# A change to a kernel

A Trainium2 kernel in Tile. Each change is traced through the code before it is run; then its result is given, and at the end why.

## The inputs

From the reference program:

~~~python
kernel_name = 'mk_conv_seq_d4_conv_nchw512_2cd87b'
~~~

The reference program's inputs, by name, type and shape:

~~~text
x: float32 [4, 512, 32, 32]
L0_conv_Wp: float32 [1536, 512]
L0_conv_bp: float32 [1536]
L0_conv_Wo: float32 [512, 512]
L0_conv_bo: float32 [512]
L1_conv_wq: float32 [64, 512]
L1_conv_bq: float32 [64]
L1_conv_wk: float32 [64, 512]
L1_conv_bk: float32 [64]
L1_conv_wv: float32 [512, 512]
L1_conv_bv: float32 [512]
L1_conv_gamma: float32 [1]
L2_conv_norm_w: float32 [512]
L2_conv_w_qkv: float32 [1536, 512]
L2_conv_b_qkv: float32 [1536]
L2_conv_w_proj: float32 [512, 512]
L2_conv_b_proj: float32 [512]
L3_conv_norm_w: float32 [512]
L3_conv_norm_b: float32 [512]
L3_conv_qkv_w: float32 [1536, 512]
L3_conv_qkv_b: float32 [1536]
L3_conv_proj_w: float32 [512, 512]
L3_conv_proj_b: float32 [512]
~~~

## The kernel

This version passes the check below. Parts that the changes do not touch are left out, as marked.

~~~python
# ... lines 1 to 3 stand in the diff
import concourse.bass as bass
import concourse.tile as tile
from concourse import mybir
from concourse._compat import with_exitstack
from concourse.bass_utils import run_bass_kernel_spmd
from concourse.masks import make_identity
F32 = mybir.dt.float32
AF = mybir.ActivationFunctionType
ALU = mybir.AluOpType
AX = mybir.AxisListType
P = 128
B = 4
C = 512
S = 1024
NC = C // P
NT = S // P
TB = 512
NTB = S // TB
QT = TB // P
M = 64
GROUP = 16
LIMIT = 1e18
COLS = [
    ("bqkv0", 12),
    ("bo0", 4),
    ("nw2", 4),
    ("bqkv2", 12),
    ("bo2", 4),
    ("nw3", 4),
    ("nb3", 4),
    ("bqkv3", 12),
    ("bo3", 4),
]
COL = {}
for _name, _n in COLS:
    COL[_name] = sum(n for _, n in COLS[: len(COL)])
NCOLS = sum(n for _, n in COLS)
@with_exitstack
def general_path(ctx: ExitStack, tc: tile.TileContext, d: dict, out: bass.AP):
    nc = tc.nc
    const = ctx.enter_context(tc.tile_pool(name="const", bufs=1))
    xpool = ctx.enter_context(tc.tile_pool(name="xpool", bufs=1))
    wpool = ctx.enter_context(tc.tile_pool(name="wpool", bufs=1))
    work = ctx.enter_context(tc.tile_pool(name="work", bufs=1))
    small = ctx.enter_context(tc.tile_pool(name="small", bufs=4))
    PSUM = bass.MemoryType.PSUM
    ps_acc = ctx.enter_context(tc.tile_pool(name="ps_acc", bufs=2, space=PSUM))
    ps_sc = ctx.enter_context(tc.tile_pool(name="ps_sc", bufs=2, space=PSUM))
    ps_tr = ctx.enter_context(tc.tile_pool(name="ps_tr", bufs=2, space=PSUM))
    def acc_tile():
        return ps_acc.tile([P, TB], F32, tag="acc", name="acc")
    def load_wqkv(src, split=False):
        t = wpool.tile([P, NC, 3 * C], F32, tag="wqkv", name="wqkv")
        v = src.rearrange("(c p) o -> p c o", p=P)
        if split:
            return t, v
        nc.sync.dma_start(t, v)
        return t
    def load_wo(src):
        t = wpool.tile([P, NC, C], F32, tag="wo", name="wo")
        nc.sync.dma_start(t, src.rearrange("(c p) o -> p c o", p=P))
        return t
    xs = [xpool.tile([P, NC, S], F32, tag=f"x{b}", name=f"x{b}") for b in range(B)]
    xin = d["x"].rearrange("b (c p) s -> b p c s", p=P)
    xout = out.rearrange("b (c p) s -> b p c s", p=P)
    cols = const.tile([P, NCOLS], F32, name="cols")
    nc.sync.dma_start(cols, d["cols"])
    wqkv, wview = load_wqkv(d["wqkv0"], split=True)
# ... lines 72 to 74 left out
    wo = load_wo(d["wo0"])
    for b in range(1, B):
        nc.sync.dma_start(xs[b], xin[b])
    wqk1 = work.tile([P, NC, 2 * M], F32, tag="xn", bufs=2, name="wqk1")
    nc.sync.dma_start(wqk1, d["wqk1"].rearrange("(c p) o -> p c o", p=P))
    wv1 = work.tile([P, NC, C], F32, tag="xn", bufs=2, name="wv1")
    nc.sync.dma_start(wv1, d["wv1"].rearrange("(c p) o -> p c o", p=P))
    bq1 = const.tile([M, 1], F32, name="bq1")
    nc.sync.dma_start(bq1, d["bq1"])
    bk1 = const.tile([P, M], F32, name="bk1")
    nc.sync.dma_start(bk1, d["bk1"].partition_broadcast(P))
    gamma = const.tile([P, 1], F32, name="gamma")
    nc.sync.dma_start(gamma, d["gamma"].partition_broadcast(P))
    ident = const.tile([P, P], F32, name="ident")
    make_identity(nc, ident)
    ones = const.tile([P, P], F32, name="ones")
# ... lines 91 to 93 left out
    gmat = const.tile([P, P // GROUP, GROUP], F32, name="gmat")
# ... lines 95 to 103 left out
    def col(name, c, p0=0, p1=P):
        return cols[p0:p1, COL[name] + c : COL[name] + c + 1]
# ... lines 106 to 109 left out
        for tb in range(NTB):
# ... lines 111 to 140 left out
        nk = max(1, hd // P)
        x = xs[b]
        items = [(qb, h, t) for qb in range(NTB) for h in range(heads) for t in range(QT)]
        probs, pts, ots = {}, {}, {}
# ... lines 145 to 152 left out
            ps = ps_sc.tile([P, S], F32, tag="sc", name="sc")
# ... lines 154 to 174 left out
                    work.tile([P, NT // 2, TB], F32, tag="pt", bufs=3, name="pt") for _ in range(2)
# ... lines 176 to 189 left out
                ots[qb] = work.tile([P, NC, TB], F32, tag="ot", name="ot")
# ... lines 191 to 204 left out
        def project_out(qb):
            ot = ots.pop(qb)
            for o in range(NC):
                ps = acc_tile()
                for c in range(NC):
                    nc.tensor.matmul(
                        ps, lhsT=wo[:, c, bass.ts(o, P)], rhs=ot[:, c, :],
                        start=(c == 0), stop=(c == NC - 1),
                    )
                xv = x[:, o, bass.ts(qb, TB)]
                nc.vector.scalar_tensor_tensor(xv, ps, col(bo, o), xv, ALU.add, ALU.add)
                if last:
                    nc.sync.dma_start(xout[b, :, o, bass.ts(qb, TB)], xv)
# ... lines 218 to 234 left out
    def attention_layer(wqkv, wo, bias, bo, heads, norm=None, after_qkv=None, last=False):
        scale = float(C // heads) ** -0.5
        steps = NTB * heads * QT
        ready = {}
        def normed(b, tb):
            ready[b, tb] = norm(b, tb)
        if norm is not None:
            for tb in range(NTB):
                normed(0, tb)
        for b in range(B):
            if norm is None:
                src = lambda tb: xs[b][:, :, bass.ts(tb, TB)]
            else:
                src = lambda tb: ready.pop((b, tb))
            q, k, v = project_qkv(wqkv, bias, scale, src)
            hooks = {}
            if norm is not None and b + 1 < B:
                for tb in range(NTB):
                    hooks[steps // 2 + tb * steps // 4] = lambda tb=tb: normed(b + 1, tb)
            if b == B - 1 and after_qkv is not None:
                after_qkv()
            attention(b, q, k, v, heads, bias, wo, bo, hooks, last)
    attention_layer(wqkv, wo, "bqkv0", "bo0", heads=8)
    wqkv = load_wqkv(d["wqkv2"])
    wo = load_wo(d["wo2"])
    bv1 = work.tile([P, C], F32, tag="pr", bufs=2, name="bv1")
    nc.sync.dma_start(bv1, d["bv1"].partition_broadcast(P))
    def softplus(z, e, u, l):
        nc.vector.scalar_tensor_tensor(e, z, -1.0, z, ALU.mult, ALU.min)
        nc.scalar.activation(e, e, AF.Exp)
        nc.vector.tensor_scalar(u, e, 1.0, None, ALU.add)
        nc.scalar.activation(l, u, AF.Ln)
        nc.vector.scalar_tensor_tensor(u, u, 1.0, e, ALU.subtract, ALU.subtract)
        nc.vector.tensor_tensor(l, l, u, ALU.subtract)
        nc.vector.scalar_tensor_tensor(z, z, 0.0, l, ALU.max, ALU.add)
    def linear_attention(b):
        x = xs[b]
        qbuf = work.tile([P, NC, S], F32, tag="q", name="qbuf")
        qf = qbuf[:M, 0, :]
        for tb in range(NTB):
# ... lines 275 to 282 left out
        kbuf = work.tile([P, 4, NT, M], F32, tag="k", name="kbuf")
        kf = kbuf[:, 0]
        ps = acc_tile()
# ... lines 286 to 303 left out
        gate = small.tile([P, NC], F32, tag="gate", name="gate")
        gsum = small.tile([P, NC], F32, tag="gsum", name="gsum")
# ... lines 306 to 309 left out
        kv = work.tile([M, C], F32, tag="pt", bufs=3, name="kv")
        ps = acc_tile()
# ... lines 312 to 316 left out
        ksum = small.tile([M, M], F32, tag="ksum", bufs=2, name="ksum")
        ps = acc_tile()
# ... lines 319 to 323 left out
        for tb in range(NTB):
# ... lines 325 to 327 left out
            rd = work.tile([M, TB], F32, tag="pt", bufs=3, name="rd")
            nc.vector.reciprocal(rd, ps[:M, :])
            nc.vector.tensor_tensor(qv, qv, rd, ALU.mult)
            for o in range(NC):
                ps = acc_tile()
                nc.tensor.matmul(ps, lhsT=kv[:, bass.ts(o, P)], rhs=qv, start=True, stop=True)
                xv = x[:, o, bass.ts(tb, TB)]
# ... lines 335 to 339 left out
    def layer_norm(b, tb):
        x = xs[b][:, :, bass.ts(tb, TB)]
        xn = work.tile([P, NC, TB], F32, tag="xn", bufs=2, name="ln")
        mean = acc_tile()
        for c in range(NC):
            nc.tensor.matmul(mean, lhsT=ones, rhs=x[:, c, :], start=(c == 0), stop=(c == NC - 1))
        for c in range(NC):
            nc.vector.scalar_tensor_tensor(
                xn[:, c, :], mean, -1.0 / C, x[:, c, :], ALU.mult, ALU.add
            )
        var = acc_tile()
        for c in range(NC):
            sq = work.tile([P, TB], F32, tag="sq", bufs=2, name="sq")
            nc.scalar.activation(sq, xn[:, c, :], AF.Square)
            nc.tensor.matmul(var, lhsT=ones, rhs=sq, start=(c == 0), stop=(c == NC - 1))
        rstd = work.tile([P, TB], F32, tag="sq", bufs=2, name="rstd")
        nc.scalar.activation(rstd, var, AF.Sqrt, bias=eps, scale=1.0 / C)
        nc.vector.reciprocal(rstd, rstd)
        for c in range(NC):
            nc.vector.scalar_tensor_tensor(
                xn[:, c, :], xn[:, c, :], col("nw2", c), rstd, ALU.mult, ALU.mult
            )
        return xn
    wqkv3 = []
    attention_layer(
        wqkv, wo, "bqkv2", "bo2", heads=1, norm=layer_norm,
        after_qkv=lambda: wqkv3.append(load_wqkv(d["wqkv3"])),
    )
    affine = {}
    def group_norm(b, tb):
        x = xs[b]
        if tb == 0:
            stats = small.tile([P, NC, NTB, nc.vector.BN_STATS_DIM], F32, tag="st", bufs=1, name="st")
            mv = small.tile([P, NC, 2], F32, tag="mv", bufs=1, name="mv")
            for c in range(NC):
                for t in range(NTB):
                    nc.vector.bn_stats(stats[:, c, t, :], x[:, c, bass.ts(t, TB)])
                nc.vector.bn_aggr(mv[:, c, :], stats[:, c, :, :].rearrange("p t s -> p (t s)"))
            g = gmat.rearrange("p a b -> p (a b)")
            ps = acc_tile()
            nc.tensor.matmul(
                ps[:, : 2 * NC], lhsT=g, rhs=mv.rearrange("p c s -> p (c s)"), start=True, stop=True
            )
            gs = small.tile([P, NC, 2], F32, tag="gs", bufs=1, name="gs")
            nc.vector.tensor_copy(gs.rearrange("p c s -> p (c s)"), ps[:, : 2 * NC])
            gm, gv = gs[:, :, 0], gs[:, :, 1]
            dm = small.tile([P, NC], F32, tag="dm", bufs=1, name="dm")
            nc.vector.tensor_tensor(dm, mv[:, :, 0], gm, ALU.subtract)
            nc.vector.tensor_tensor(dm, dm, dm, ALU.mult)
            ps = acc_tile()
            nc.tensor.matmul(ps[:, :NC], lhsT=g, rhs=dm, start=True, stop=True)
            a = small.tile([P, NC], F32, tag="ga", bufs=2, name="ga")
            sh = small.tile([P, NC], F32, tag="gb", bufs=2, name="gb")
            nc.vector.tensor_tensor(a, ps[:, :NC], gv, ALU.add)
            nc.scalar.activation(a, a, AF.Sqrt, bias=eps)
            nc.vector.reciprocal(a, a)
            nc.vector.tensor_tensor(a, a, cols[:, COL["nw3"] : COL["nw3"] + NC], ALU.mult)
            nc.vector.tensor_tensor(sh, gm, a, ALU.mult)
            nc.vector.tensor_tensor(sh, cols[:, COL["nb3"] : COL["nb3"] + NC], sh, ALU.subtract)
            affine[b] = a, sh
        a, sh = affine[b]
        xn = work.tile([P, NC, TB], F32, tag="xn", bufs=2, name="gn")
        for c in range(NC):
            nc.vector.tensor_scalar(
                xn[:, c, :], x[:, c, bass.ts(tb, TB)], a[:, c : c + 1], sh[:, c : c + 1],
                ALU.mult, ALU.add,
            )
        return xn
    wo = load_wo(d["wo3"])
    attention_layer(wqkv3[0], wo, "bqkv3", "bo3", heads=4, norm=group_norm, last=True)
@with_exitstack
def plain_path(ctx: ExitStack, tc: tile.TileContext, d: dict, out: bass.AP, count):
    nc = tc.nc
    const = ctx.enter_context(tc.tile_pool(name="const", bufs=1))
# ... lines 414 to 431 stand in the diff
        nc.sync.dma_start(t, src.rearrange("(c p) o -> p c o", p=P))
        return t
    def load_bv(src):
        t = wpool.tile([P, C], F32, tag="bv", name="bv")
        nc.sync.dma_start(t, src.partition_broadcast(P))
        return t
    xs = [xpool.tile([P, NC, S], F32, tag=f"x{b}", name=f"x{b}") for b in range(B)]
    xin = d["x"].rearrange("b (c p) s -> b p c s", p=P)
# ... lines 440 to 469 stand in the diff
        out=gmat, in_=gmat, pattern=[[-GROUP, P // GROUP], [0, GROUP]],
        compare_op=ALU.is_ge, fill=0.0, base=0, channel_multiplier=1,
    )
    nc.gpsimd.affine_select(
        out=gmat, in_=gmat, pattern=[[GROUP, P // GROUP], [0, GROUP]],
        compare_op=ALU.is_ge, fill=0.0, base=GROUP - 1, channel_multiplier=-1,
# ... lines 476 to 487 stand in the diff
        v = work.tile([P, NT, C], F32, tag="v", name="v")
        for tb in range(NTB):
# ... lines 490 to 500 stand in the diff
                    )
                else:
# ... lines 503 to 520 stand in the diff
        x = xs[b]
        groups = NC // nk
        nsteps = NT if pair else NT // 2
        steps = [
            (qb, g, i) for qb in range(NTB) for g in range(groups) for i in range(nsteps)
        ]
# ... lines 527 to 547 stand in the diff
                nc.vector.tensor_tensor(acc, acc, pt, ALU.add)
            if i == nsteps - 1 and not pair:
                nc.vector.tensor_tensor(acc[:, 0, :], acc[:, 0, :], acc[:, 1, :], ALU.add)
        def values(n):
            qb, g, i = steps[n]
            pt = pts.pop(n)
            if i == 0:
                outs[qb, g] = [acc_tile() for _ in range(nk)]
            for s in range(2):
                j = i if pair else 2 * i + s
                first, final = j == 0, j == NT - 1
                for m, ps in enumerate(outs[qb, g]):
                    c0 = (g * nk + m) * P
                    if pair:
                        ps = ps[s * hd : (s + 1) * hd, :]
                        lhsT = v[:, j, c0 + s * hd : c0 + (s + 1) * hd]
                    else:
                        lhsT = v[:, j, c0 : c0 + P]
# ... lines 566 to 572 stand in the diff
                        ps[s * hd : (s + 1) * hd, :], lhsT=ones[:, :hd], rhs=acc[:, s, :],
                        start=True, stop=True,
# ... lines 575 to 602 stand in the diff
                    nc.sync.dma_start(xout[b, :, o, bass.ts(qb, TB)], xv)
        per = 2 if pair else 1
        parts = []
        for m in range(0, len(steps) + 2, per):
            for n in range(m, m + per):
                if n < len(steps):
                    scores(n)
            for n in range(m, m + per):
                if n >= 2:
                    values(n - 2)
                    qb, g, i = steps[n - 2]
# ... lines 614 to 658 stand in the diff
        nc.vector.tensor_scalar(u, e, 1.0, None, ALU.add)
        nc.scalar.activation(l, u, AF.Ln)
        nc.vector.scalar_tensor_tensor(u, u, 1.0, e, ALU.subtract, ALU.subtract)
        nc.vector.tensor_tensor(l, l, u, ALU.subtract)
# ... lines 663 to 768 stand in the diff
            mv = small.tile([P, NC, 2], F32, tag="mv", bufs=1, name="mv")
            for c in range(NC):
# ... lines 771 to 816 stand in the diff
    flag = ctx.enter_context(tc.tile_pool(name="flag", bufs=1))
    count = flag.tile([1, 1], mybir.dt.int32, name="count")
    plain_path(tc, d, out, count)
    good = nc.values_load(count, min_val=0, max_val=P)
    with tc.If(good < P):
        general_path(tc, d, out)
def kernel(**inputs):
    f = {n: np.asarray(a) for n, a in inputs.items()}
    t = lambda a: np.ascontiguousarray(a.T)
    by_part = lambda a: a.reshape(8, 3, 64, -1).transpose(1, 0, 2, 3).reshape(1536, -1)
    vectors = [
# ... lines 828 to 830 left out
        f["L2_conv_b_qkv"],
# ... lines 832 to 837 left out
    arrays = {
        "x": np.ascontiguousarray(f["x"].reshape(B, C, S)),
        "cols": t(np.concatenate(vectors).reshape(NCOLS, P)),
        "wqkv0": t(by_part(f["L0_conv_Wp"])),
        "wo0": t(f["L0_conv_Wo"]),
        "wqk1": t(np.concatenate([f["L1_conv_wq"], f["L1_conv_wk"]])),
        "wv1": t(f["L1_conv_wv"]),
        "bq1": np.ascontiguousarray(f["L1_conv_bq"].reshape(M, 1)),
        "bk1": np.ascontiguousarray(f["L1_conv_bk"]),
        "bv1": np.ascontiguousarray(f["L1_conv_bv"]),
        "gamma": np.ascontiguousarray(f["L1_conv_gamma"]),
        "wqkv2": t(f["L2_conv_w_qkv"]),
# ... lines 850 to 857 stand in the diff
    d = {
        n: nc.dram_tensor(f"in_{n}", a.shape, mybir.dt.from_np(a.dtype), kind="ExternalInput").ap()
        for n, a in arrays.items()
    }
    out = nc.dram_tensor("out_0", (B, C, S), F32, kind="ExternalOutput").ap()
    with tile.TileContext(nc) as tc:
        conv_seq(tc, d, out)
    r = run_bass_kernel_spmd(nc, [{f"in_{n}": a for n, a in arrays.items()}], core_ids=[0])
    return np.asarray(r.results[0]["out_0"]).reshape(B, C, 32, 32)
~~~

## The check

Each version is built for the chip and then run in the instruction-level simulator with its race detector on. The run must end, and the outputs must be finite and agree with the reference within bounds. A version can fail by a data race, a semaphore race, a deadlock, NaN or inf, wrong values, a read of memory that it has not written, or a refusal by the build. The simulator fills memory that was never written with NaN and refuses most reads of bytes that still belong to an earlier tile. Tile gives a tile its slot at its first write; tiles of one tag take their slots in the order in which the code first writes them, while other ready work may be reordered; a deadlock over slots is found when the kernel is built.

## Change 1, to the kernel above

~~~diff
--- before.py
+++ after.py
@@ -1,3 +1,4 @@
+import itertools
 from contextlib import ExitStack
 import numpy as np
 import concourse.bacc as bacc
@@ -414,18 +415,25 @@
     xpool = ctx.enter_context(tc.tile_pool(name="xpool", bufs=1))
     wpool = ctx.enter_context(tc.tile_pool(name="wpool", bufs=1))
     work = ctx.enter_context(tc.tile_pool(name="work", bufs=1))
-    small = ctx.enter_context(tc.tile_pool(name="small", bufs=4))
+    small = ctx.enter_context(tc.tile_pool(name="small", bufs=2))
     PSUM = bass.MemoryType.PSUM
     ps_acc = ctx.enter_context(tc.tile_pool(name="ps_acc", bufs=4, space=PSUM))
     ps_sc = ctx.enter_context(tc.tile_pool(name="ps_sc", bufs=2, space=PSUM))
     def acc_tile():
         return ps_acc.tile([P, TB], F32, tag="acc", name="acc")
-    def load_wqkv(src, split=False):
+    def two_tile(name):
+        return ps_sc.tile([P, 2, TB], F32, tag="sc", name=name)
+    def row_tile(name):
+        return work.tile([P, TB], F32, tag="row", bufs=3, name=name)
+    def pt_tile(name):
+        return work.tile([P, 2, TB], F32, tag="pt", bufs=4, name=name)
+    def sum_tile(name):
+        return work.tile([P, 2, TB], F32, tag="sum", bufs=2, name=name)
+    def chunks_tile(tag, name, bufs=1):
+        return work.tile([P, NC, TB], F32, tag=tag, bufs=bufs, name=name)
+    def load_wqkv(src):
         t = wpool.tile([P, NC, 3 * C], F32, tag="wqkv", name="wqkv")
-        v = src.rearrange("(c p) o -> p c o", p=P)
-        if split:
-            return t, v
-        nc.sync.dma_start(t, v)
+        nc.sync.dma_start(t, src.rearrange("(c p) o -> p c o", p=P))
         return t
     def load_wo(src):
         t = wpool.tile([P, NC, C], F32, tag="wo", name="wo")
@@ -440,30 +448,37 @@
     xout = out.rearrange("b (c p) s -> b p c s", p=P)
     cols = const.tile([P, NCOLS], F32, name="cols")
     nc.sync.dma_start(cols, d["cols"])
-    wqkv, wview = load_wqkv(d["wqkv0"], split=True)
+    wqkv0 = wpool.tile([P, NC, 3 * C], F32, tag="wqkv", name="wqkv")
+    wview = d["wqkv0"].rearrange("(c p) o -> p c o", p=P)
     for c in range(NC):
         nc.sync.dma_start(xs[0][:, c, :], xin[0, :, c, :])
-        nc.sync.dma_start(wqkv[:, c, :], wview[:, c, :])
-    bv = load_bv(d["bv0"])
-    wo = load_wo(d["wo0"])
+        nc.sync.dma_start(wqkv0[:, c, :], wview[:, c, :])
+    bv0 = load_bv(d["bv0"])
+    wo0 = load_wo(d["wo0"])
     for b in range(1, B):
         nc.sync.dma_start(xs[b], xin[b])
-    wqk1 = work.tile([P, NC, 2 * M], F32, tag="xn", bufs=2, name="wqk1")
+    wv1 = chunks_tile("xn", "wv1", 2)
+    nc.sync.dma_start(wv1, d["wv1"].rearrange("(c p) o -> p c o", p=P))
+    block1 = chunks_tile("xn", "block1", 2)
+    wqk1 = block1[:, 0, :].rearrange("p (c o) -> p c o", c=NC)
     nc.sync.dma_start(wqk1, d["wqk1"].rearrange("(c p) o -> p c o", p=P))
-    wv1 = work.tile([P, NC, C], F32, tag="xn", bufs=2, name="wv1")
-    nc.sync.dma_start(wv1, d["wv1"].rearrange("(c p) o -> p c o", p=P))
-    bq1 = const.tile([M, 1], F32, name="bq1")
-    nc.sync.dma_start(bq1, d["bq1"])
-    bk1 = const.tile([P, M], F32, name="bk1")
-    nc.sync.dma_start(bk1, d["bk1"].partition_broadcast(P))
+    feat = block1[:, 1:3, :].rearrange("p a s -> p (a s)")
+    kv = block1[:M, 3, :]
+    bv1 = const.tile([M, C], F32, name="bv1")
+    nc.sync.dma_start(bv1, d["bv1"].partition_broadcast(M))
+    bqk1 = const.tile([P, 1], F32, name="bqk1")
+    nc.sync.dma_start(bqk1, d["bqk1"])
     gamma = const.tile([P, 1], F32, name="gamma")
     nc.sync.dma_start(gamma, d["gamma"].partition_broadcast(P))
+    ident = const.tile([P, P], F32, name="ident")
+    make_identity(nc, ident)
     ones = const.tile([P, P], F32, name="ones")
     nc.vector.memset(ones, 1.0)
     eps = const.tile([P, 1], F32, name="eps")
     nc.vector.memset(eps, 1e-5)
-    top = const.tile([P, TB], F32, name="top")
-    nc.vector.memset(top, 0.0)
+    UNITS = B * NTB * (NC + 1 + NC)
+    tops = const.tile([P, 2, UNITS], F32, name="tops")
+    unit = itertools.count()
     gmat = const.tile([P, P // GROUP, GROUP], F32, name="gmat")
     nc.vector.memset(gmat, 1.0 / GROUP)
     nc.gpsimd.affine_select(
@@ -476,12 +491,24 @@
     )
     def col(name, c, p0=0, p1=P):
         return cols[p0:p1, COL[name] + c : COL[name] + c + 1]
-    later = []
+    def product(ps, lhs, rhs):
+        for c in range(NC):
+            nc.tensor.matmul(ps, lhsT=lhs(c), rhs=rhs(c), start=(c == 0), stop=(c == NC - 1))
+    later, pieces = [], []
     def tick():
         for item in later:
             item[0] -= 1
         while later and later[0][0] <= 0:
             later.pop(0)[1]()
+    def slot():
+        tick()
+        if pieces:
+            pieces.pop(0)()
+    def flush():
+        while later:
+            later.pop(0)[1]()
+        while pieces:
+            pieces.pop(0)()
     def project_qkv(wqkv, bv, bias, scale, src):
         q = work.tile([P, NC, S], F32, tag="q", name="q")
         k = work.tile([P, NC, S], F32, tag="k", name="k")
@@ -490,11 +517,7 @@
             xb = src(tb)
             for o in range(2 * NC):
                 ps = acc_tile()
-                for c in range(NC):
-                    nc.tensor.matmul(
-                        ps, lhsT=wqkv[:, c, bass.ts(o, P)], rhs=xb[:, c, :],
-                        start=(c == 0), stop=(c == NC - 1),
-                    )
+                product(ps, lambda c: wqkv[:, c, bass.ts(o, P)], lambda c: xb[:, c, :])
                 if o < NC:
                     nc.vector.tensor_scalar(
                         q[:, o, bass.ts(tb, TB)], ps, col(bias, o), scale, ALU.add, ALU.mult
@@ -503,18 +526,16 @@
                     nc.scalar.activation(
                         k[:, o - NC, bass.ts(tb, TB)], ps, AF.Identity, bias=col(bias, o)
                     )
-                tick()
+                slot()
             for t in range(QT):
                 ps = acc_tile()
-                for c in range(NC):
-                    nc.tensor.matmul(
-                        ps, lhsT=xb[:, c, bass.ts(t, P)], rhs=wqkv[:, c, 2 * C : 3 * C],
-                        start=(c == 0), stop=(c == NC - 1),
-                    )
+                product(
+                    ps, lambda c: xb[:, c, bass.ts(t, P)], lambda c: wqkv[:, c, 2 * C : 3 * C]
+                )
                 nc.vector.tensor_tensor(v[:, tb * QT + t, :], ps, bv, ALU.add)
-                tick()
+                slot()
         return q, k, v
-    def attention(b, q, k, v, heads, wo, bo, hooks, last):
+    def attention(b, q, key, v, heads, wo, bo, hooks={}, last=False):
         hd = C // heads
         nk = max(1, hd // P)
         pair = hd < P
@@ -527,21 +548,21 @@
         pts, accs, outs, ots = {}, {}, {}, {}
         def scores(n):
             qb, g, i = steps[n]
-            ps = ps_sc.tile([P, 2, TB], F32, tag="sc", name="sc")
+            ps = two_tile("sc")
             for s in range(2):
                 p0, p1 = (s * hd, (s + 1) * hd) if pair else (0, P)
                 j = i if pair else 2 * i + s
                 for m in range(nk):
                     c = g * nk + m
                     nc.tensor.matmul(
-                        ps[:, s, :], lhsT=k[p0:p1, c, bass.ts(j, P)],
-                        rhs=q[p0:p1, c, bass.ts(qb, TB)], start=(m == 0), stop=(m == nk - 1),
-                    )
-            pt = work.tile([P, 2, TB], F32, tag="pt", bufs=4, name="pt")
+                        ps[:, s, :], lhsT=key(c, j)[p0:p1, :], rhs=q[p0:p1, c, bass.ts(qb, TB)],
+                        start=(m == 0), stop=(m == nk - 1),
+                    )
+            pt = pt_tile("pt")
             nc.scalar.activation(pt, ps, AF.Exp)
             pts[n] = pt
             if i == 1:
-                accs[qb, g] = acc = work.tile([P, 2, TB], F32, tag="sum", bufs=2, name="sum")
+                accs[qb, g] = acc = sum_tile("sum")
                 nc.vector.tensor_tensor(acc, pts[n - 1], pt, ALU.add)
             elif i > 1:
                 acc = accs[qb, g]
@@ -566,7 +587,7 @@
                     nc.tensor.matmul(ps, lhsT=lhsT, rhs=pt[:, s, :], start=first, stop=final)
         def normalise(qb, g):
             acc = accs.pop((qb, g))
-            ps = ps_sc.tile([P, 2, TB], F32, tag="sc", name="rowsum")[:, 0, :]
+            ps = acc_tile() if groups > 1 else two_tile("rowsum")[:, 0, :]
             if pair:
                 for s in range(2):
                     nc.tensor.matmul(
@@ -575,28 +596,29 @@
                     )
             else:
                 nc.tensor.matmul(ps, lhsT=ones, rhs=acc[:, 0, :], start=True, stop=True)
-            rd = work.tile([P, TB], F32, tag="sq", bufs=3, name="rd")
+            rd = row_tile("rd")
             nc.vector.reciprocal(rd, ps)
-            nc.vector.tensor_tensor(top, top, ps, ALU.max)
-            if g == 0:
-                ots[qb] = work.tile([P, NC, TB], F32, tag="ot", name="ot")
-            for m, o in enumerate(outs.pop((qb, g))):
-                nc.vector.tensor_tensor(ots[qb][:, g * nk + m, :], o, rd, ALU.mult)
-            nc.vector.tensor_tensor(top, top, rd, ALU.max)
+            n = next(unit)
+            if wo is None:
+                for m, o in enumerate(outs.pop((qb, g))):
+                    t = row_tile("t")
+                    nc.vector.tensor_tensor(t, o, rd, ALU.mult)
+                    xv = x[:, m, bass.ts(qb, TB)]
+                    nc.vector.scalar_tensor_tensor(
+                        xv, t, bo[:, m : m + 1], xv, ALU.add, ALU.add
+                    )
+            else:
+                if g == 0:
+                    ots[qb] = chunks_tile("ot", "ot")
+                for m, o in enumerate(outs.pop((qb, g))):
+                    nc.vector.tensor_tensor(ots[qb][:, g * nk + m, :], o, rd, ALU.mult)
+            nc.vector.tensor_reduce(tops[:, 0, n : n + 1], ps, AX.X, ALU.max)
+            nc.vector.tensor_reduce(tops[:, 1, n : n + 1], rd, AX.X, ALU.max)
         def project_out(qb):
             ot = ots.pop(qb)
             for o in range(NC):
-                if groups > 1:
-                    ps = acc_tile()
-                else:
-                    if o % 2 == 0:
-                        two = ps_sc.tile([P, 2, TB], F32, tag="sc", name="proj")
-                    ps = two[:, o % 2, :]
-                for c in range(NC):
-                    nc.tensor.matmul(
-                        ps, lhsT=wo[:, c, bass.ts(o, P)], rhs=ot[:, c, :],
-                        start=(c == 0), stop=(c == NC - 1),
-                    )
+                ps = acc_tile()
+                product(ps, lambda c: wo[:, c, bass.ts(o, P)], lambda c: ot[:, c, :])
                 xv = x[:, o, bass.ts(qb, TB)]
                 nc.vector.scalar_tensor_tensor(xv, ps, col(bo, o), xv, ALU.add, ALU.add)
                 if last:
@@ -614,45 +636,14 @@
                     tick()
                     if i == nsteps - 1:
                         later.append([1, lambda qb=qb, g=g: normalise(qb, g)])
-                        if g == groups - 1:
-                            later.append([3, lambda qb=qb: project_out(qb)])
+                        if g == groups - 1 and wo is not None:
+                            later.append([2 * per + 1, lambda qb=qb: project_out(qb)])
                 while parts:
-                    parts.pop()()
-                if n in hooks and (rest := hooks[n]()):
-                    parts.append(rest)
-    def flush():
-        while later:
-            later.pop(0)[1]()
-    def attention_layer(wqkv, wo, bv, bias, bo, heads, norm=None, after_qkv=None, last=False):
-        scale = float(C // heads) ** -0.5
-        nsteps = NTB * min(heads, NC) * (NT if heads > NC else NT // 2)
-        ready = {}
-        def normed(b, tb):
-            ready[b, tb], rest = norm(b, tb)
-            return rest
-        if norm is not None:
-            for rest in [normed(0, tb) for tb in range(NTB)]:
-                if rest:
-                    rest()
-        for b in range(B):
-            if norm is None:
-                src = lambda tb: xs[b][:, :, bass.ts(tb, TB)]
-            else:
-                src = lambda tb: ready.pop((b, tb))
-            q, k, v = project_qkv(wqkv, bv, bias, scale, src)
-            flush()
-            hooks = {}
-            if norm is not None and b + 1 < B:
-                for tb in range(NTB):
-                    hooks[nsteps // 2 + tb * nsteps // 4] = lambda tb=tb: normed(b + 1, tb)
-            if b == B - 1 and after_qkv is not None:
-                after_qkv()
-            attention(b, q, k, v, heads, wo, bo, hooks, last)
-        flush()
-    attention_layer(wqkv, wo, bv, "bqkv0", "bo0", heads=8)
-    wqkv = load_wqkv(d["wqkv2"])
-    wo = load_wo(d["wo2"])
-    bv1 = load_bv(d["bv1"])
+                    parts.pop(0)()
+                if n in hooks:
+                    parts.extend(hooks[n]() or [])
+        while parts:
+            parts.pop(0)()
     def softplus(z, e, u, l):
         nc.vector.scalar_tensor_tensor(e, z, -1.0, z, ALU.mult, ALU.min)
         nc.scalar.activation(e, e, AF.Exp)
@@ -663,106 +654,158 @@
         nc.vector.scalar_tensor_tensor(z, z, 0.0, l, ALU.max, ALU.add)
     def linear_attention(b):
         x = xs[b]
-        qbuf = work.tile([P, NC, S], F32, tag="q", name="qbuf")
-        qf = qbuf[:M, 0, :]
-        for tb in range(NTB):
-            ps = acc_tile()
+        t = {}
+        flat = lambda tile: tile.rearrange("p a s -> p (a s)")
+        def features(tb):
+            if tb == 0:
+                t["ps"] = two_tile("feat")
+            product(
+                t["ps"][:, tb, :], lambda c: wqk1[:, c, :], lambda c: x[:, c, bass.ts(tb, TB)]
+            )
+            if tb == NTB - 1:
+                nc.scalar.activation(feat, flat(t.pop("ps")), AF.Identity, bias=bqk1)
+                softplus(feat, flat(sum_tile("e")), flat(sum_tile("u")), flat(pt_tile("l")))
+        def gates():
+            gate = t["gate"] = small.tile([P, NC], F32, tag="gate", name="gate")
+            gsum = small.tile([P, NC], F32, tag="gsum", name="gsum")
+            nc.vector.tensor_reduce(gate, x, AX.X, ALU.max)
             for c in range(NC):
+                copy = flat(pt_tile("copy"))
+                nc.scalar.activation(copy, x[:, c, :], AF.Identity, accum_out=gsum[:, c : c + 1])
+            nc.vector.scalar_tensor_tensor(gate, gsum, 1.0 / S, gate, ALU.mult, ALU.add)
+            nc.vector.tensor_scalar(gate, gate, gamma, None, ALU.mult)
+        def transpose_x(i):
+            ps = two_tile("xt")
+            for s in range(2):
+                for c in range(NC):
+                    nc.tensor.transpose(
+                        ps[:, s, bass.ts(c, P)], x[:, c, bass.ts(2 * i + s, P)], ident
+                    )
+            t["xt", i] = pt_tile("xt")
+            if i % 2:
+                nc.vector.tensor_copy(t["xt", i], ps)
+            else:
+                nc.scalar.copy(t["xt", i], ps)
+        def transpose_keys():
+            ps = two_tile("keys")[:, 0, :]
+            for j in range(NT):
+                nc.tensor.transpose(ps[:, bass.ts(j, M)], feat[M:, bass.ts(j, P)], ident[M:, M:])
+            kf = row_tile("kf")
+            nc.scalar.copy(kf, ps)
+            t["kf"] = kf.rearrange("p (t m) -> p t m", m=M)
+            t["part"] = small.tile([P, M], F32, tag="kpart", name="kpart")
+            nc.vector.tensor_reduce(t["part"], kf.rearrange("p (t m) -> p m t", m=M), AX.X, ALU.add)
+        def keys_times_x(i):
+            if i == 0:
+                t["kx"] = acc_tile()
+            xt = t.pop(("xt", i))
+            for s in range(2):
+                j = 2 * i + s
                 nc.tensor.matmul(
-                    ps[:M, :], lhsT=wqk1[:, c, 0:M], rhs=x[:, c, bass.ts(tb, TB)],
-                    start=(c == 0), stop=(c == NC - 1),
-                )
-            nc.scalar.activation(qf[:, bass.ts(tb, TB)], ps[:M, :], AF.Identity, bias=bq1)
-        softplus(qf, qbuf[:M, 1, :], qbuf[:M, 2, :], qbuf[:M, 3, :])
-        kbuf = work.tile([P, 4, NT, M], F32, tag="k", name="kbuf")
-        kf = kbuf[:, 0]
-        ps = acc_tile()
-        for t in range(NT):
+                    t["kx"][:M, :], lhsT=t["kf"][:, j, :], rhs=xt[:, s, :],
+                    start=(j == 0), stop=(j == NT - 1),
+                )
+            if i == NT // 2 - 1:
+                kx = sum_tile("kx")[:M, 0, :]
+                nc.scalar.copy(kx, t["kx"][:M, :])
+                t["kx"] = kx
+        def sum_keys():
+            ps = two_tile("ksum")[:M, 0, :M]
+            nc.tensor.matmul(ps, lhsT=t["part"], rhs=ones[:, :M], start=True, stop=True)
+            t["ksum"] = small.tile([M, M], F32, tag="ksum", name="ksum")
+            nc.vector.tensor_scalar(t["ksum"], ps, 1e-6, None, ALU.add)
+            t["kcol"] = small.tile([M, 1], F32, tag="kcol", name="kcol")
+            nc.vector.tensor_copy(t["kcol"], ps[:, :1])
+        def divide_queries():
+            ps = two_tile("denom")
+            for tb in range(NTB):
+                nc.tensor.matmul(
+                    ps[:M, tb, :], lhsT=t["ksum"], rhs=feat[:M, bass.ts(tb, TB)],
+                    start=True, stop=True,
+                )
+            for tb in range(NTB):
+                qv = feat[:M, bass.ts(tb, TB)]
+                rd = row_tile("rdq")[:M, :]
+                nc.vector.reciprocal(rd, ps[:M, tb, :])
+                nc.vector.tensor_tensor(qv, qv, rd, ALU.mult)
+        def transpose_kx():
+            ps = two_tile("kxt")[:, 0, : NC * M]
             for c in range(NC):
+                nc.tensor.transpose(
+                    ps[:, bass.ts(c, M)], t["kx"][:, bass.ts(c, P)], ident[:M, :M]
+                )
+            t["kxt"] = small.tile([P, NC, M], F32, tag="kxt", bufs=1, name="kxt")
+            nc.scalar.copy(t["kxt"].rearrange("p c m -> p (c m)"), ps)
+        def keys_times_values():
+            ps = two_tile("kv")[:M, 0, :]
+            product(ps, lambda c: t["kxt"][:, c, :], lambda c: wv1[:, c, :])
+            nc.vector.scalar_tensor_tensor(kv, bv1, t["kcol"], ps, ALU.mult, ALU.add)
+        def update(tb, half):
+            ps = two_tile("upd")
+            for s in range(2):
                 nc.tensor.matmul(
-                    ps[:, bass.ts(t, M)], lhsT=x[:, c, bass.ts(t, P)], rhs=wqk1[:, c, M : 2 * M],
-                    start=(c == 0), stop=(c == NC - 1),
-                )
-        for t in range(NT):
-            nc.vector.tensor_tensor(kf[:, t, :], ps[:, bass.ts(t, M)], bk1, ALU.add)
-        softplus(kf, kbuf[:, 1], kbuf[:, 2], kbuf[:, 3])
-        v = work.tile([P, NT, C], F32, tag="v", name="v1")
-        for t in range(NT):
-            ps = acc_tile()
-            for c in range(NC):
-                nc.tensor.matmul(
-                    ps, lhsT=x[:, c, bass.ts(t, P)], rhs=wv1[:, c, :],
-                    start=(c == 0), stop=(c == NC - 1),
-                )
-            nc.vector.tensor_tensor(v[:, t, :], ps, bv1, ALU.add)
-        gate = small.tile([P, NC], F32, tag="gate", name="gate")
-        gsum = small.tile([P, NC], F32, tag="gsum", name="gsum")
-        nc.vector.tensor_reduce(gate, x, AX.X, ALU.max)
-        nc.vector.tensor_reduce(gsum, x, AX.X, ALU.add)
-        nc.vector.scalar_tensor_tensor(gate, gsum, 1.0 / S, gate, ALU.mult, ALU.add)
-        nc.vector.tensor_scalar(gate, gate, gamma, None, ALU.mult)
-        kv = work.tile([M, C], F32, tag="ot", name="kv")
-        ps = acc_tile()
-        for t in range(NT):
-            nc.tensor.matmul(
-                ps[:M, :], lhsT=kf[:, t, :], rhs=v[:, t, :], start=(t == 0), stop=(t == NT - 1)
-            )
-        nc.scalar.copy(kv, ps[:M, :])
-        ksum = small.tile([M, M], F32, tag="ksum", bufs=2, name="ksum")
-        ps = acc_tile()
-        for t in range(NT):
-            nc.tensor.matmul(
-                ps[:M, :M], lhsT=kf[:, t, :], rhs=ones[:, :M], start=(t == 0), stop=(t == NT - 1)
-            )
-        nc.vector.tensor_scalar(ksum, ps[:M, :M], 1e-6, None, ALU.add)
-        for tb in range(NTB):
-            qv = qf[:, bass.ts(tb, TB)]
-            ps = acc_tile()
-            nc.tensor.matmul(ps[:M, :], lhsT=ksum, rhs=qv, start=True, stop=True)
-            rd = work.tile([M, TB], F32, tag="sq", bufs=3, name="rd")
-            nc.vector.reciprocal(rd, ps[:M, :])
-            nc.vector.tensor_tensor(qv, qv, rd, ALU.mult)
-            for o in range(NC):
-                ps = acc_tile()
-                nc.tensor.matmul(ps, lhsT=kv[:, bass.ts(o, P)], rhs=qv, start=True, stop=True)
+                    ps[:, s, :], lhsT=kv[:, bass.ts(2 * half + s, P)],
+                    rhs=feat[:M, bass.ts(tb, TB)], start=True, stop=True,
+                )
+            for s in range(2):
+                o = 2 * half + s
                 xv = x[:, o, bass.ts(tb, TB)]
                 nc.vector.scalar_tensor_tensor(
-                    xv, ps, gate[:, o : o + 1], xv, ALU.mult, ALU.add
-                )
-    for b in range(B):
-        linear_attention(b)
-    def layer_norm(b, tb):
+                    xv, ps[:, s, :], t["gate"][:, o : o + 1], xv, ALU.mult, ALU.add
+                )
+        def both(*fs):
+            return lambda: [f() for f in fs]
+        return [
+            lambda: features(0),
+            lambda: features(1),
+            lambda: transpose_x(0),
+            lambda: transpose_x(1),
+            lambda: transpose_x(2),
+            gates,
+            transpose_keys,
+            lambda: transpose_x(3),
+            both(lambda: keys_times_x(0), lambda: keys_times_x(1)),
+            both(sum_keys, lambda: keys_times_x(2)),
+            both(divide_queries, lambda: keys_times_x(3)),
+            transpose_kx,
+            keys_times_values,
+            *[lambda tb=tb, h=h: update(tb, h) for tb in range(NTB) for h in range(2)],
+        ]
+    def layer_norm(b, tb, xn):
         x = xs[b][:, :, bass.ts(tb, TB)]
-        xn = work.tile([P, NC, TB], F32, tag="xn", bufs=2, name="ln")
-        ps = ps_sc.tile([P, 2, TB], F32, tag="sc", name="lnsums")
-        mean, var = ps[:, 0, :], ps[:, 1, :]
-        for c in range(NC):
-            nc.tensor.matmul(mean, lhsT=ones, rhs=x[:, c, :], start=(c == 0), stop=(c == NC - 1))
-        for c in range(NC):
-            nc.vector.scalar_tensor_tensor(
-                xn[:, c, :], mean, -1.0 / C, x[:, c, :], ALU.mult, ALU.add
-            )
-        def rest():
+        t = {}
+        def center():
+            s = row_tile("s")
+            nc.vector.tensor_tensor(s, x[:, 0, :], x[:, 1, :], ALU.add)
+            for c in range(2, NC):
+                nc.vector.tensor_tensor(s, s, x[:, c, :], ALU.add)
+            t["ps"] = two_tile("lnsums")
+            mean = t["ps"][:, 0, :]
+            nc.tensor.matmul(mean, lhsT=ones, rhs=s, start=True, stop=True)
             for c in range(NC):
-                sq = work.tile([P, TB], F32, tag="sq", bufs=3, name="sq")
+                nc.vector.scalar_tensor_tensor(
+                    xn[:, c, :], mean, -1.0 / C, x[:, c, :], ALU.mult, ALU.add
+                )
+            for c in range(NC):
+                sq = row_tile("sq")
                 nc.scalar.activation(sq, xn[:, c, :], AF.Square)
-                nc.tensor.matmul(var, lhsT=ones, rhs=sq, start=(c == 0), stop=(c == NC - 1))
-            rstd = work.tile([P, TB], F32, tag="sq", bufs=3, name="rstd")
+                if c == 0:
+                    t["sq"] = sq
+                else:
+                    nc.vector.tensor_tensor(t["sq"], t["sq"], sq, ALU.add)
+        def scale():
+            var = t["ps"][:, 1, :]
+            nc.tensor.matmul(var, lhsT=ones, rhs=t["sq"], start=True, stop=True)
+            rstd = row_tile("rstd")
             nc.scalar.activation(rstd, var, AF.Sqrt, bias=eps, scale=1.0 / C)
             nc.vector.reciprocal(rstd, rstd)
             for c in range(NC):
                 nc.vector.scalar_tensor_tensor(
                     xn[:, c, :], xn[:, c, :], col("nw2", c), rstd, ALU.mult, ALU.mult
                 )
-        return xn, rest
-    bv = load_bv(d["bv2"])
-    wqkv3 = []
-    attention_layer(
-        wqkv, wo, bv, "bqkv2", "bo2", heads=1, norm=layer_norm,
-        after_qkv=lambda: wqkv3.append(load_wqkv(d["wqkv3"])),
-    )
+        return [center, scale]
     affine = {}
-    def group_norm(b, tb):
+    def group_norm(b, tb, xn):
         x = xs[b]
         if tb == 0:
             stats = small.tile([P, NC, NTB, nc.vector.BN_STATS_DIM], F32, tag="st", bufs=1, name="st")
@@ -771,46 +814,155 @@
                 for t in range(NTB):
                     nc.vector.bn_stats(stats[:, c, t, :], x[:, c, bass.ts(t, TB)])
                 nc.vector.bn_aggr(mv[:, c, :], stats[:, c, :, :].rearrange("p t s -> p (t s)"))
-            g = gmat.rearrange("p a b -> p (a b)")
-            ps = acc_tile()
+        g = gmat.rearrange("p a b -> p (a b)")
+        t = {}
+        def means():
+            ps = two_tile("gmean")[:, 0, : 2 * NC]
             nc.tensor.matmul(
-                ps[:, : 2 * NC], lhsT=g, rhs=mv.rearrange("p c s -> p (c s)"), start=True, stop=True
+                ps, lhsT=g, rhs=mv.rearrange("p c s -> p (c s)"), start=True, stop=True
             )
-            gs = small.tile([P, NC, 2], F32, tag="gs", bufs=1, name="gs")
-            nc.vector.tensor_copy(gs.rearrange("p c s -> p (c s)"), ps[:, : 2 * NC])
-            gm, gv = gs[:, :, 0], gs[:, :, 1]
-            dm = small.tile([P, NC], F32, tag="dm", bufs=1, name="dm")
-            nc.vector.tensor_tensor(dm, mv[:, :, 0], gm, ALU.subtract)
+            gs = t["gs"] = small.tile([P, NC, 2], F32, tag="gs", bufs=1, name="gs")
+            nc.vector.tensor_copy(gs.rearrange("p c s -> p (c s)"), ps)
+            dm = t["dm"] = small.tile([P, NC], F32, tag="dm", bufs=1, name="dm")
+            nc.vector.tensor_tensor(dm, mv[:, :, 0], gs[:, :, 0], ALU.subtract)
             nc.vector.tensor_tensor(dm, dm, dm, ALU.mult)
-            ps = acc_tile()
-            nc.tensor.matmul(ps[:, :NC], lhsT=g, rhs=dm, start=True, stop=True)
-            a = small.tile([P, NC], F32, tag="ga", bufs=2, name="ga")
-            sh = small.tile([P, NC], F32, tag="gb", bufs=2, name="gb")
-            nc.vector.tensor_tensor(a, ps[:, :NC], gv, ALU.add)
+        def variances():
+            gm, gv = t["gs"][:, :, 0], t["gs"][:, :, 1]
+            ps = two_tile("gvar")[:, 0, :NC]
+            nc.tensor.matmul(ps, lhsT=g, rhs=t["dm"], start=True, stop=True)
+            a = small.tile([P, NC], F32, tag="ga", name="ga")
+            sh = small.tile([P, NC], F32, tag="gb", name="gb")
+            nc.vector.tensor_tensor(a, ps, gv, ALU.add)
             nc.scalar.activation(a, a, AF.Sqrt, bias=eps)
             nc.vector.reciprocal(a, a)
             nc.vector.tensor_tensor(a, a, cols[:, COL["nw3"] : COL["nw3"] + NC], ALU.mult)
             nc.vector.tensor_tensor(sh, gm, a, ALU.mult)
             nc.vector.tensor_tensor(sh, cols[:, COL["nb3"] : COL["nb3"] + NC], sh, ALU.subtract)
             affine[b] = a, sh
-        a, sh = affine[b]
-        xn = work.tile([P, NC, TB], F32, tag="xn", bufs=2, name="gn")
-        for c in range(NC):
-            nc.vector.tensor_scalar(
-                xn[:, c, :], x[:, c, bass.ts(tb, TB)], a[:, c : c + 1], sh[:, c : c + 1],
-                ALU.mult, ALU.add,
+        def scale():
+            a, sh = affine[b]
+            for c in range(NC):
+                nc.vector.tensor_scalar(
+                    xn[:, c, :], x[:, c, bass.ts(tb, TB)], a[:, c : c + 1], sh[:, c : c + 1],
+                    ALU.mult, ALU.add,
+                )
+        return [means, variances, scale] if tb == 0 else [scale]
+    with tc.manual_schedule(engines={mybir.EngineType.PE}):
+        for b in range(B):
+            if b > 0:
+                pieces.extend([lambda: None] * 5 + linear_attention(b - 1))
+            q, k, v = project_qkv(
+                wqkv0, bv0, "bqkv0", 64.0**-0.5, lambda tb: xs[b][:, :, bass.ts(tb, TB)]
             )
-        return xn, None
-    wo = load_wo(d["wo3"])
-    bv = load_bv(d["bv3"])
-    attention_layer(wqkv3[0], wo, bv, "bqkv3", "bo3", heads=4, norm=group_norm, last=True)
-    ok = const.tile([P, TB], F32, name="ok")
-    nc.vector.tensor_scalar(ok, top, LIMIT, None, ALU.is_le)
-    row = const.tile([P, 1], F32, name="row")
-    nc.vector.tensor_reduce(row, ok, AX.X, ALU.min)
-    ps = acc_tile()
-    nc.tensor.matmul(ps[:1, :1], lhsT=row, rhs=ones[:, :1], start=True, stop=True)
-    nc.vector.tensor_copy(count, ps[:1, :1])
+            flush()
+            attention(b, q, lambda c, j: k[:, c, bass.ts(j, P)], v, 8, wo0, "bo0")
+        w2 = wpool.tile([P, 3 * NC, C], F32, tag="wqkv", name="w2")
+        nc.sync.dma_start(w2, d["w2"].rearrange("(c p) o -> p c o", p=P))
+        flush()
+        wo2 = load_wo(d["wo2"])
+        def normed_tiles(b):
+            if b % 2 == 0:
+                t = work.tile([P, NTB, NC, TB], F32, tag="k", name="ln")
+                return [t[:, tb, :, :] for tb in range(NTB)]
+            return [chunks_tile("xn", "ln", 2) for _ in range(NTB)]
+        xn = normed_tiles(0)
+        norms = [layer_norm(0, tb, xn[tb]) for tb in range(NTB)]
+        lin = linear_attention(B - 1)
+        norms[0][0]()
+        pieces.extend([lin[0], lin[1], norms[0][1], norms[1][0], lin[2], norms[1][1], *lin[3:]])
+        gq = chunks_tile("ot", "gq")
+        hv = w2[:, :NC, :]
+        for dst, left, right in ((gq, 0, w2[:, NC : 2 * NC, :]), (hv, 2 * NC, wo2)):
+            for o in range(NC):
+                ps = acc_tile()
+                product(
+                    ps, lambda c: w2[:, left + c, bass.ts(o, P)], lambda c: right[:, c, :]
+                )
+                nc.scalar.copy(dst[:, o, :], ps)
+                slot()
+            if dst is gq:
+                ps = acc_tile()
+                for o in range(NC):
+                    product(
+                        ps[:, o : o + 1], lambda c: w2[:, NC + c, bass.ts(o, P)],
+                        lambda c: col("bqkv2", c),
+                    )
+                    product(
+                        ps[:, NC + o : NC + o + 1], lambda c: wo2[:, c, bass.ts(o, P)],
+                        lambda c: col("bqkv2", 2 * NC + c),
+                    )
+                uq = const.tile([P, NC], F32, name="uq")
+                nc.vector.tensor_scalar(uq, ps[:, :NC], float(C) ** -0.5, None, ALU.mult)
+                bo2 = const.tile([P, NC], F32, name="bo2")
+                nc.vector.tensor_tensor(
+                    bo2, ps[:, NC : 2 * NC], cols[:, COL["bo2"] : COL["bo2"] + NC], ALU.add
+                )
+        wo3 = load_wo(d["wo3"])
+        bv3 = load_bv(d["bv3"])
+        for b in range(B):
+            q = work.tile([P, NC, S], F32, tag="q", name="q")
+            v = work.tile([P, NT, C], F32, tag="v", name="v")
+            for tb in range(NTB):
+                for o in range(NC):
+                    if b > 0 and tb == 0 and o < 2:
+                        two = two_tile("first") if o == 0 else two
+                        ps = two[:, o, :]
+                    else:
+                        ps = acc_tile()
+                    product(ps, lambda c: gq[:, c, bass.ts(o, P)], lambda c: xn[tb][:, c, :])
+                    nc.scalar.activation(
+                        q[:, o, bass.ts(tb, TB)], ps, AF.Identity, bias=uq[:, o : o + 1],
+                        scale=float(C) ** -0.5,
+                    )
+                    slot()
+                for t in range(QT):
+                    ps = acc_tile()
+                    product(ps, lambda c: xn[tb][:, c, bass.ts(t, P)], lambda c: hv[:, c, :])
+                    nc.vector.tensor_copy(v[:, tb * QT + t, :], ps)
+                    slot()
+            flush()
+            hooks = {}
+            if b + 1 < B:
+                after = normed_tiles(b + 1)
+                for tb in range(NTB):
+                    hooks[2 + 2 * tb] = lambda tb=tb: layer_norm(b + 1, tb, after[tb])
+            else:
+                wqkv3 = load_wqkv(d["wqkv3"])
+                first = chunks_tile("ot", "gn")
+                hooks[1] = lambda: group_norm(0, 0, first)
+            attention(
+                b, q, lambda c, j: xn[j // QT][:, c, bass.ts(j % QT, P)], v, 1, None, bo2, hooks
+            )
+            if b + 1 < B:
+                xn = after
+        def group_normed(b, tb, ready):
+            ready[tb] = chunks_tile("xn", "gn", 2)
+            return group_norm(b, tb, ready[tb])
+        ready = {0: first}
+        for part in group_normed(0, 1, ready):
+            part()
+        for b in range(B):
+            q, k, v = project_qkv(wqkv3, bv3, "bqkv3", 128.0**-0.5, lambda tb: ready[tb])
+            flush()
+            hooks = {}
+            if b + 1 < B:
+                ready = {}
+                for tb in range(NTB):
+                    hooks[NT + tb * NT] = (
+                        lambda tb=tb, ready=ready: group_normed(b + 1, tb, ready)
+                    )
+            attention(
+                b, q, lambda c, j: k[:, c, bass.ts(j, P)], v, 4, wo3, "bo3", hooks, True
+            )
+        flush()
+        assert next(unit) == UNITS
+        ok = const.tile([P, 2 * UNITS], F32, name="ok")
+        nc.vector.tensor_scalar(ok, tops.rearrange("p a n -> p (a n)"), LIMIT, None, ALU.is_le)
+        row = const.tile([P, 1], F32, name="row")
+        nc.vector.tensor_reduce(row, ok, AX.X, ALU.min)
+        ps = acc_tile()
+        nc.tensor.matmul(ps[:1, :1], lhsT=row, rhs=ones[:, :1], start=True, stop=True)
+        nc.vector.tensor_copy(count, ps[:1, :1])
 @with_exitstack
 def conv_seq(ctx: ExitStack, tc: tile.TileContext, d: dict, out: bass.AP):
     nc = tc.nc
@@ -850,8 +1002,11 @@
         "wo2": t(f["L2_conv_w_proj"]),
         "wqkv3": t(f["L3_conv_qkv_w"]),
         "wo3": t(f["L3_conv_proj_w"]),
+        "bqk1": np.ascontiguousarray(
+            np.concatenate([f["L1_conv_bq"], f["L1_conv_bk"]]).reshape(2 * M, 1)
+        ),
         "bv0": np.ascontiguousarray(by_part(f["L0_conv_bp"]).ravel()[2 * C :]),
-        "bv2": np.ascontiguousarray(f["L2_conv_b_qkv"][2 * C :]),
+        "w2": np.ascontiguousarray(f["L2_conv_w_qkv"]),
         "bv3": np.ascontiguousarray(f["L3_conv_qkv_b"][2 * C :]),
     }
     nc = bacc.Bacc("TRN2", target_bir_lowering=False, num_devices=1)
~~~

### Trace

1. Hunks in order.
- Imports: `itertools`.
- Pools: `small` gets 2 buffers. New helpers are `two_tile` (tag `sc`, 2 slots of 4 KiB), `row_tile` (tag `row`, 3), `pt_tile` (4), `sum_tile` (2) and `chunks_tile`.
- Loads: `wv1` and `block1` take the two `xn` slots. `feat`, `kv` and `wqk1` are views of `block1`. `bqk1`, `bv1`, `ident` and `tops` are const.
- Queues: `pieces` and `slot()` are added, and `flush()` now also empties `pieces`.
- Attention: `normalise` takes its row sum from `acc` when `groups > 1`, else from `sc`. It writes `tops` and may update x directly.
- Linear attention becomes a list of closures. Both norms take a given `xn` and return parts.
- The driver runs under `tc.manual_schedule(engines={mybir.EngineType.PE})`. Layer 2 uses products of weights.
- Host: `bqk1` and `w2` are added, and `bv2` goes.

2. PSUM space. `ps_acc` is 4 slots of 2 KiB, and `ps_sc` is 2 slots of 4 KiB. That is 4 + 4 = 8 banks, exactly the memory. No fifth `acc` slot exists.

3. Is every element of `tops` written before `ok` reads it? Layer 0 has `groups` = 4, 2 query blocks and 4 batches, so 32 units. Layer 2 has 8, and layer 3 has 32. The sum of 72 equals 4·2·(4+1+4), and each unit writes both planes over all partitions. Closed by `assert next(unit) == UNITS`.

4. Could linear attention for batch b−1 read x before the last layer-0 projection is traced? Here `per` = 2, so `project_out` is queued at `2 * per + 1` = 5. Each `slot()` ticks before it pops a piece. The fifth tick projects, the fifth piece is an empty lambda, and the sixth piece is `features(0)`. The list has 5 + 17 = 22 entries for 24 slots. The order holds.

5. `pt` in linear attention. `l` is freed after softplus. `xt` 0, 1 and 2 stay live, the four `copy` tiles pass through the remaining slot, and `xt` 3 then takes it. Four live tiles fit four slots. In `row`, `t["sq"]` is kept while the later `sq` tiles pass through the other slots, which also fits.

6. Operands. `feat[M:, bass.ts(j, P)]` with `ident[M:, M:]` both start at partition 64, and the output is [128, 64] in PSUM. `kv` is written on DVE from `bv1`, `kcol` and one PSUM tensor, so only one tensor input is in PSUM. No GpSimd instruction touches PSUM. These operands are legal.

7. Folded weights. `gq` sums over outputs Wq times Wk, with input channels on its rows. `uq` is Wk against the query bias. The key bias gives a term constant over keys, which softmax removes. `hv` overwrites `w2[:, :NC, :]` only after the `gq` products that read it. Its left operand starts at `2 * NC`, so it reads only the value block and `wo2`. `bo2` carries the value bias through `wo2`. The numbers agree.

Several one-column groups share the bank of one `ps`. Each group finishes before the next begins, and the Trainium skill's PSUM page says `first_mm` clears bits, not data, so earlier columns survive.

8. Layer 2 attention by hand. `heads` = 1 gives `hd` = 512, `nk` = 4, `groups` = 1, `nsteps` = 4, eight steps and `per` = 1.
- m=2: `values(0)` runs `outs[qb, g] = [acc_tile() for _ in range(nk)]`, and all four `acc` slots are taken.
- m=5: `scores(5)`, then `values(3)`, the last of qb 0. `tick()` runs before `later.append([1, lambda qb=qb, g=g: normalise(qb, g)])`, so nothing is normalised yet.
- m=6: `scores(6)`, then `values(4)` with i = 0, which asks for four more `acc` tiles. Only the `tick()` after it calls `normalise(0, 0)`.

9. Can `values(4)` get a slot? The old tiles are released after `nc.vector.tensor_tensor(t, o, rd, ALU.mult)`. That needs `rd`, which needs `nc.tensor.matmul(ps, lhsT=ones, rhs=acc[:, 0, :], start=True, stop=True)`. The row-sum tile comes from `sc`, so it wants no `acc` slot itself. Its matmul, however, is traced after every matmul of `values(4)`.

Before the change the same tracing order existed, with no manual block around it. The scheduler was free to issue the ready row-sum matmul while `values(4)` waited. Now `with tc.manual_schedule(engines={mybir.EngineType.PE}):` encloses this code. Read as its name says, TensorE keeps the written order. The first `values(4)` matmul waits for an `acc` slot, the slot waits for DVE, DVE waits for the row sum, and the row sum stands behind `values(4)` on TensorE. That is a cycle.

10. Is there an escape at that point? `hooks` has keys 2 and 4, and their parts contain norm work only. `flush()` ran before `attention`. Nothing calls `normalise(0, 0)` earlier, and `ps_acc` still has `bufs=4`.

11. The entries to later batches are similar. `values(7)` runs at m=9, and its `normalise` stays queued when the loop ends. For b > 0 in layer 2 the first product uses `two_tile("first")`, so it needs no `acc` slot, and the following `slot()` normalises. That place closes.

After batch 3, however, layer 3 begins with `project_qkv`. Its first `ps = acc_tile()` and `product` precede its first `slot()`, and no `flush()` stands between. Four tiles of `outs` are still held, which is the same cycle a second time.

12. Do layers 0 and 3 show it internally? There `nk` = 1: the old output, the next output and the row sum take three of four `acc` slots. Projection tiles follow after `normalise`. No cycle arises.

13. Remaining tags. In layer 2 `k` and `xn` alternate by batch for the normalised tiles, and the previous reader is traced earlier each time. `first` takes `ot` after the last `gq` product. These close.

14. Weighing. Arithmetic, initial writes and tile lifetimes close. The fault met first is the layer-2 step m=6: four held `acc` tiles whose release lies behind the waiting matmul on TensorE. With TensorE in written order it holds on every schedule. The printed lines do not define the manual block, so a looser meaning that still lets ready TensorE work pass would remove it. The forecast is a deadlock over `acc` slots, found when the kernel is built.

Verdict before the run: it deadlocks (chance of passing: 37 in 100).

### Result

The version deadlocked.

~~~text
DeadlockException: Deadlock detected!
Tile wqkv_5187 (needed by I-5188, InstDMACopy from kernel.py::436) is waiting for a slot of tag 'wqkv' (without tag= or offset=, a tile's tag is its name) of pool 'wpool' (bufs=1); all of that tag's slots are held by w2_3667.
Tile acc_4280 (needed by I-4284, InstMatmult from kernel.py::587) is waiting for a slot of tag 'acc' (without tag= or offset=, a tile's tag is its name) of pool 'ps_acc' (bufs=4); all of that tag's slots are held by acc_4137, acc_4138, acc_4139, acc_4140.
If the tiles on a line above must be live at the same time, raise bufs= for their tag or give some of them another tag.
  line 1018, in kernel: with tile.TileContext(nc) as tc:
~~~

## Trying a fix

Steps 8 and 9 found it: acc_4137 to acc_4140 are the old outputs, and acc_4280 belongs to `values(4)`, whose first matmul is I-4284. The wqkv_5187 line, with w2_3667 held, only follows. Normalising at once when `groups == 1` also closes step 11's layer-3 entry.

~~~diff
--- before.py
+++ after.py
@@ -636,5 +636,8 @@
                     tick()
                     if i == nsteps - 1:
-                        later.append([1, lambda qb=qb, g=g: normalise(qb, g)])
+                        if groups == 1:
+                            normalise(qb, g)
+                        else:
+                            later.append([1, lambda qb=qb, g=g: normalise(qb, g)])
                         if g == groups - 1 and wo is not None:
                             later.append([2 * per + 1, lambda qb=qb: project_out(qb)])
~~~

In layer 2 the row-sum matmul now stands directly after the last value matmul, so all four `acc` tiles are released before `values(4)` and before layer 3. The row sum needs one `sc` slot after `scores(5)`, whose tile is freed by its exponential, and `row` holds `rd` plus passing `t` tiles within three slots. Layers 0 and 3 keep their order. The remaining risk is a later fault that the build never reached. Chance of passing: 82 in 100.

The patched version passed the check.

The run confirms that the patched version builds and meets the bounds; it was not run on a chip. The patch cures the fault, since the row-sum matmul now comes before the one that waits for its slots. It changes the written order in layer 2 alone: that matmul no longer stands behind `scores(6)` and `values(4)` or, after the last step of a batch, behind the first product that follows. No run tested the layer-3 entry alone.

## Why change 1 failed

The deciding rule is Tile's slot reuse: a tile of a full tag waits for the last use of one of the tiles that hold its slots. If every such use depends on a TensorE instruction written behind the waiting matmul, an engine held to the written order can never reach it. That a tile takes its slot at its first write is stated with the check; the in-order reading comes from the name `manual_schedule` and is borne out by both runs.

Before the change the normalisation was queued just as late, but no manual block enclosed it, so the ready row sum was free to go first.

On a chip. The build stops while the instructions are being ordered, so no program exists and nothing reaches a chip.

The trace in hindsight. The forecast of a deadlock was right, and steps 8 and 9 decided it. Step 9 rested on a guess, "Read as its name says, TensorE keeps the written order", since the block's definition is not printed; the results support it. Step 11 named a second cycle at the entry to layer 3. The build stopped earlier, so that one was not seen by itself. In the patched version `values(7)` is followed at once by its `normalise`, so no `acc` slot is held there. The trace did not foresee the message's `wqkv` line, which adds no separate cycle: the readers of `w2` are traced before that load.

To carry over. When a change fixes an engine's issue order, check each release of slots that depends on an instruction of that engine: that instruction must be written before the first one on the same engine that has to wait for those slots. Here the row-sum matmul had to precede `values(4)`, with `nk` = 4 tiles in a pool of `bufs=4`.
